# The final two adjacency chunks of the last strip are loaded, split and multiplied in bank-sized pieces

A Trainium2 kernel in raw Bass, reviewed for correctness before it was run.

## The reference

~~~python
import numpy as np
import jax
import jax.numpy as jnp
def _softmax(x, axis=-1):
    return jax.nn.softmax(x, axis=axis)
def _gelu(x):
    return jax.nn.gelu(x, approximate=True)
def _silu(x):
    return jax.nn.silu(x)
def _sigmoid(x):
    return jax.nn.sigmoid(x)
def _layernorm(x, axis=-1, eps=1e-05):
    m = jnp.mean(x, axis=axis, keepdims=True)
    v = jnp.var(x, axis=axis, keepdims=True)
    return (x - m) / jnp.sqrt(v + eps)
def _scatter_add(tgt, idx, src, axis=0):
    return tgt.at[idx].add(src)
def _segment_sum(src, seg, n):
    return jax.ops.segment_sum(src, seg, n)
kernel_name = 'mk_adj_preln_d1_adj_r2_75d04e'
def setup_inputs(seed: int=0):
    np.random.seed(seed)
    _w = jnp.asarray
    def _rec_inputs():
        import jax
        import jax.numpy as jnp
        _gk = jax.random.key(seed)
        x = -0.0005207 + 1.001 * jax.random.normal(jax.random.fold_in(_gk, 1), (8192, 128), jnp.float32)
        _a = jax.random.bernoulli(jax.random.fold_in(_gk, 2), 0.000488281, (8192, 8192))
        _a = jnp.logical_or(_a, jnp.eye(8192, dtype=bool))
        _af = _a.astype(jnp.float32)
        _af = _af * jax.random.uniform(jax.random.fold_in(_gk, 3), (8192, 8192), jnp.float32, 0.05, 1)
        adj = _af
        return (x, adj)
    x, adj = _rec_inputs()
    def _L0_gnn_setup():
        import jax, jax.numpy as jnp
        import numpy as np
        N = 8192
        F_IN = 128
        F_OUT = 128
        key = jax.random.key(seed)
        k1, k2, k3, k4 = jax.random.split(key, 4)
        x = jax.random.normal(k1, (N, F_IN), dtype=jnp.float32)
        adj = jax.random.uniform(k2, (N, N), dtype=jnp.float32)
        bound = 1.0 / np.sqrt(2 * F_IN)
        W = jax.random.uniform(k3, (F_OUT, 2 * F_IN), minval=-bound, maxval=bound, dtype=jnp.float32)
        b = jax.random.uniform(k4, (F_OUT,), minval=-bound, maxval=bound, dtype=jnp.float32)
        return {'x': x, 'adj': adj, 'W': W, 'b': b}
    _L0_gnn_all = _L0_gnn_setup()
    _L0_gnn_in = {k: v for k, v in _L0_gnn_all.items() if k in ('W', 'b')}
    del _L0_gnn_all
    return {'x': x, 'adj': adj, 'L0_gnn_W': _L0_gnn_in['W'], 'L0_gnn_b': _L0_gnn_in['b']}
def reference(x, adj, L0_gnn_W, L0_gnn_b):
    import jax
    import jax.numpy as jnp
    def _L0_gnn_ref(x, adj, W, b):
        import jax, jax.numpy as jnp
        import numpy as np
        N = 8192
        F_IN = 128
        F_OUT = 128
        neigh = adj @ x
        W_self = W[:, :F_IN]
        W_neigh = W[:, F_IN:]
        return x @ W_self.T + neigh @ W_neigh.T + b
    h = jnp.maximum(_layernorm(x, axis=-1), 0.0)
    x = x + _L0_gnn_ref(h, adj, L0_gnn_W, L0_gnn_b)
    return x
_drawn_inputs = setup_inputs
def setup_inputs(seed=0):
    import zlib
    import numpy as np
    out = dict(_drawn_inputs(seed))
    spreads = {}
    factors = {}
    for name, (base, spread) in spreads.items():
        noise = np.random.default_rng([zlib.crc32(name.encode()), seed]).standard_normal(out[name].shape)
        drawn = base * np.exp(spread * noise) if base else spread * noise
        out[name] = jnp.asarray(drawn.astype(out[name].dtype))
    for name, factor in factors.items():
        out[name] = (out[name] * factor).astype(out[name].dtype)
    return out
~~~

## The kernel before

This version passed the check below.

~~~python
from contextlib import ExitStack
import concourse.bass as bass
from concourse import mybir
F32 = mybir.dt.float32
F32R = mybir.dt.float32r
ALU = mybir.AluOpType
ACT = mybir.ActivationFunctionType
P = 128
N = 8192
D = 128
EPS = 1e-5
BANK = 512
TILES = N // P
CHUNK = 2048
PER = CHUNK // BANK
GROUPS = TILES // PER
WIDE = CHUNK // BANK
STRIP_CHUNKS = TILES // PER
CHUNKS = TILES + (GROUPS - WIDE) * STRIP_CHUNKS
UNROLL = 3
BODY = UNROLL * STRIP_CHUNKS
LOOP_START = WIDE + 2
LAST = GROUPS - 1
ROUNDS = (LAST - LOOP_START) // UNROLL
RAW = 6
HI = 3
LO = 2
STAGES = 2
SLOTS = 3
HALF = BANK // 2
assert BODY % RAW == BODY % HI == BODY % LO == UNROLL % SLOTS == 0 and LOOP_START + ROUNDS * UNROLL == LAST
STATS = [(0, 4, None, 4), (4, 8, 0, 4), (8, 16, 1, 4), (16, 32, 3, 2), (32, 48, 11, 1), (48, 64, 27, 1)]
def gathered(i):
    a, b, first, rate = STATS[i]
    return first + (b - a) // rate - 1
def rooted(i):
    return gathered(i) + (1 if i == 1 else 2)
def inverted(i):
    return gathered(i) + (1 if i == 1 else 3)
assert all(inverted(i) < STATS[i][0] - 2 or i == 1 for i in range(1, len(STATS)))
def first_chunk(strip):
    return TILES + (strip - WIDE) * STRIP_CHUNKS
def bank_of(strip):
    return strip if strip < WIDE else WIDE + (strip - WIDE) % SLOTS
def graph_layer(nc, x, adj, w_t, bias, out):
    with ExitStack() as ctx:
        def sb(name, shape, dt=F32):
            return ctx.enter_context(nc.sbuf_tensor(name, shape, dt))
        def sem(name):
            return ctx.enter_context(nc.semaphore(name))
        base = sb("base", [P, TILES, D])
        h_hi = sb("h_hi", [P, TILES, D], F32R)
        h_lo = sb("h_lo", [P, TILES, D], F32R)
        raw = sb("raw", [P, RAW, CHUNK])
        a_hi = sb("a_hi", [P, HI, CHUNK], F32R)
        a_lo = sb("a_lo", [P, LO, CHUNK], F32R)
        h = sb("h", [P, STAGES, PER, D])
        h_t = sb("h_t", [P, PER * P])
        strip_sb = sb("strip_sb", [P, SLOTS, BANK])
        w_self = sb("w_self", [P, D])
        w_neigh = sb("w_neigh", [P, D])
        bias_rows = sb("bias_rows", [P, D])
        identity = sb("identity", [P, P])
        moments = sb("moments", [P, TILES, 6])
        mean_var = sb("mean_var", [P, TILES, 2])
        var_eps = sb("var_eps", [P, TILES])
        std = sb("std", [P, TILES])
        guess = sb("guess", [P, TILES])
        scratch = sb("scratch", [P, TILES])
        rstd = sb("rstd", [P, TILES])
        shift = sb("shift", [P, TILES])
        psum = [ctx.enter_context(nc.psum_tensor(f"bank{i}", [P, BANK], F32)) for i in range(8)]
        half_ps = psum[0:2]
        turned_ps = psum[6]
        self_ps = psum[7]
        x_loaded = [sem(f"x_loaded{i}") for i in range(len(STATS))]
        consts_loaded = sem("consts_loaded")
        raw_loaded = [sem(f"raw_loaded{i}") for i in range(RAW)]
        out_stored = [sem(f"out_stored{i}") for i in range(SLOTS)]
        identity_zero = sem("identity_zero")
        identity_ready = sem("identity_ready")
        moments_ready = sem("moments_ready")
        mean_var_ready = sem("mean_var_ready")
        var_ready = sem("var_ready")
        std_ready = sem("std_ready")
        newton_step = sem("newton_step")
        norm_ready = sem("norm_ready")
        h_ready = sem("h_ready")
        h_hi_ready = sem("h_hi_ready")
        h_lo_ready = sem("h_lo_ready")
        turned = sem("turned")
        h_t_ready = sem("h_t_ready")
        self_done = sem("self_done")
        self_added = sem("self_added")
        bias_added = sem("bias_added")
        hi_ready = sem("hi_ready")
        lo_ready = sem("lo_ready")
        chunk_used = sem("chunk_used")
        neigh_ready = sem("neigh_ready")
        projected = sem("projected")
        out_ready = sem("out_ready")
        piece_loaded = [sem(f"piece_loaded{i}") for i in range(PER)]
        half_neigh_ready = sem("half_neigh_ready")
        half_projected = sem("half_projected")
        half_out_ready = sem("half_out_ready")
        half_stored = sem("half_stored")
        block = ctx.enter_context(nc.Block())
        @block.sync
        def _(sp):
            def load_x(i):
                a, b, _, _ = STATS[i]
                sp.dma_start(base[:, a:b, :], x[:, a:b, :]).then_inc(x_loaded[i], 16)
            def load_chunk(c, slot, wait):
                if wait:
                    sp.wait_ge(lo_ready, c - RAW + 1)
                sp.dma_start(raw[:, slot, :], adj[c, :, :]).then_inc(raw_loaded[slot], 16)
            def strip_loads(strip, r, chunks):
                for k in range(chunks):
                    n = first_chunk(strip) + k
                    load_chunk(r * BODY + n, n % RAW, True)
            load_x(0)
            for c in range(TILES):
                load_chunk(c, c % RAW, c >= RAW)
                for i in range(1, len(STATS)):
                    if c == max(0, STATS[i][2] - 1):
                        load_x(i)
            for strip in range(WIDE, LOOP_START):
                strip_loads(strip, 0, STRIP_CHUNKS)
            with sp.Fori(0, ROUNDS) as r:
                for u in range(UNROLL):
                    strip_loads(LOOP_START + u, r, STRIP_CHUNKS)
            strip_loads(LAST, 0, STRIP_CHUNKS - 1)
            sp.wait_ge(lo_ready, CHUNKS - RAW)
            for n in range(PER):
                piece = slice(n * BANK, (n + 1) * BANK)
                sp.dma_start(raw[:, (CHUNKS - 1) % RAW, piece], adj[CHUNKS - 1, :, piece]).then_inc(piece_loaded[n], 16)
            for n in range(2):
                sp.wait_ge(half_out_ready, n + 1)
                half = slice(n * HALF, (n + 1) * HALF)
                sp.dma_start(out[LAST, :, half], strip_sb[:, LAST % SLOTS, half]).then_inc(half_stored, 16)
            for slot in range(SLOTS):
                sp.wait_ge(out_stored[slot], 16 * len(range(slot, LAST, SLOTS)))
            sp.wait_ge(half_stored, 2 * 16)
        @block.gpsimd
        def _(pool):
            nc.gpsimd.memset(identity[:], 0.0).then_inc(identity_zero, 1)
            pool.wait_ge(identity_zero, 1)
            nc.gpsimd.affine_select(out=identity[:], in_=identity[:], compare_op=ALU.not_equal, fill=1.0,
                                    base=0, pattern=[[-1, P]], channel_multiplier=1).then_inc(identity_ready, 1)
            def store(strip, slot):
                pool.wait_ge(out_ready, strip + 1)
                pool.dma_start(out[strip, :, :], strip_sb[:, slot, :]).then_inc(out_stored[slot], 16)
            for strip in range(LOOP_START):
                store(strip, strip % SLOTS)
            with pool.Fori(0, ROUNDS) as r:
                for u in range(UNROLL):
                    store(r * UNROLL + (LOOP_START + u), (LOOP_START + u) % SLOTS)
        @block.scalar
        def _(act):
            act.dma_start(w_self[:], w_t[0:D, :]).then_inc(consts_loaded, 16)
            act.dma_start(w_neigh[:], w_t[D:2 * D, :]).then_inc(consts_loaded, 16)
            act.dma_start(bias_rows[:], bias.to_broadcast([P, D])).then_inc(consts_loaded, 16)
            def split_hi(c, raw_slot, loads, hi_slot, wait):
                act.wait_ge(raw_loaded[raw_slot], loads)
                if wait:
                    act.wait_ge(chunk_used, c - HI + 1)
                nc.scalar.copy(a_hi[:, hi_slot, :], raw[:, raw_slot, :]).then_inc(hi_ready, 1)
            def root(i):
                a, b, _, _ = STATS[i]
                act.wait_ge(var_ready, i + 1)
                nc.scalar.activation(std[:, a:b], var_eps[:, a:b], ACT.Sqrt).then_inc(std_ready, 1)
            def normalise(g):
                i = [n for n, (a, b, _, _) in enumerate(STATS) if a <= g * PER < b][0]
                act.wait_ge(norm_ready, i + 1)
                if g >= STAGES:
                    act.wait_ge(turned, g - STAGES + 1)
                    act.wait_ge(h_lo_ready, g - STAGES + 1)
                for n in range(PER):
                    t = g * PER + n
                    last = nc.scalar.activation(h[:, g % STAGES, n, :], base[:, t, :], ACT.Relu,
                                                bias=shift[:, t:t + 1], scale=rstd[:, t:t + 1])
                last.then_inc(h_ready, 1)
                act.wait_ge(h_ready, g + 1)
                nc.scalar.copy(h_hi[:, g * PER:(g + 1) * PER, :], h[:, g % STAGES, :, :]).then_inc(h_hi_ready, 1)
            def bring_h_t(g):
                act.wait_ge(turned, g + 1)
                if g:
                    act.wait_ge(self_done, g)
                nc.scalar.copy(h_t[:], turned_ps[:]).then_inc(h_t_ready, 1)
            def bring_neigh(slot, bank, chunks, stores):
                act.wait_ge(chunk_used, chunks)
                if stores is not None:
                    act.wait_ge(out_stored[slot], stores)
                nc.scalar.copy(strip_sb[:, slot, :], psum[bank][:]).then_inc(neigh_ready, 1)
            root(0)
            normalise(0)
            for c in range(TILES):
                split_hi(c, c % RAW, 16 * (c // RAW + 1), c % HI, c >= HI)
                g, step = divmod(c, PER)
                for i in range(1, len(STATS)):
                    if c == rooted(i):
                        root(i)
                if step == 2 and g + 1 < GROUPS:
                    normalise(g + 1)
                if step == 3:
                    bring_h_t(g)
            def strip_splits(strip, r, chunks):
                for k in range(chunks):
                    n = first_chunk(strip) + k
                    split_hi(r * BODY + n, n % RAW, r * (16 * BODY // RAW) + 16 * (n // RAW + 1), n % HI, True)
                    if strip == WIDE:
                        if 4 <= k < 3 + WIDE:
                            bring_neigh((k - 4) % SLOTS, bank_of(k - 4), TILES, None)
                        if k == 11:
                            bring_neigh((strip - 1) % SLOTS, bank_of(strip - 1), TILES, 16)
                    elif k == 4:
                        bring_neigh((strip - 1) % SLOTS, bank_of(strip - 1), r * BODY + first_chunk(strip),
                                    r * 16 + 16 * ((strip - 1) // SLOTS))
            for strip in range(WIDE, LOOP_START):
                strip_splits(strip, 0, STRIP_CHUNKS)
            with act.Fori(0, ROUNDS) as r:
                for u in range(UNROLL):
                    strip_splits(LOOP_START + u, r, STRIP_CHUNKS)
            strip_splits(LAST, 0, STRIP_CHUNKS - 1)
            act.wait_ge(chunk_used, CHUNKS - HI)
            for n in range(PER):
                piece = slice(n * BANK, (n + 1) * BANK)
                act.wait_ge(piece_loaded[n], 16)
                nc.scalar.copy(a_hi[:, (CHUNKS - 1) % HI, piece], raw[:, (CHUNKS - 1) % RAW, piece]).then_inc(hi_ready, 1)
            act.wait_ge(out_stored[LAST % SLOTS], 16 * (LAST // SLOTS))
            act.wait_ge(chunk_used, CHUNKS)
            for n in range(2):
                half = slice(n * HALF, (n + 1) * HALF)
                nc.scalar.copy(strip_sb[:, LAST % SLOTS, half], psum[bank_of(LAST)][:, half]).then_inc(half_neigh_ready, 1)
        @block.vector
        def _(dve):
            def split_lo(c, raw_slot, hi_slot, lo_slot, wait):
                dve.wait_ge(hi_ready, c + 1)
                if wait:
                    dve.wait_ge(chunk_used, c - LO + 1)
                nc.vector.tensor_tensor(a_lo[:, lo_slot, :], raw[:, raw_slot, :],
                                        a_hi[:, hi_slot, :].bitcast(F32), ALU.subtract).then_inc(lo_ready, 1)
            def gather(a, b):
                for t in range(a, b):
                    last = nc.vector.bn_stats(moments[:, t, :], base[:, t, :])
                last.then_inc(moments_ready, b - a)
                dve.wait_ge(moments_ready, b)
                for t in range(a, b):
                    last = nc.vector.bn_aggr(mean_var[:, t, :], moments[:, t, :])
                last.then_inc(mean_var_ready, b - a)
            def add_eps(i):
                a, b, _, _ = STATS[i]
                dve.wait_ge(mean_var_ready, b)
                nc.vector.tensor_scalar(var_eps[:, a:b], mean_var[:, a:b, 1], EPS, None, ALU.add).then_inc(var_ready, 1)
            def invert(i):
                a, b, _, _ = STATS[i]
                v, y, s = var_eps[:, a:b], guess[:, a:b], scratch[:, a:b]
                dve.wait_ge(std_ready, i + 1)
                nc.vector.reciprocal(y, std[:, a:b]).then_inc(newton_step, 1)
                dve.wait_ge(newton_step, 5 * i + 1)
                nc.vector.tensor_tensor(s, v, y, ALU.mult).then_inc(newton_step, 1)
                dve.wait_ge(newton_step, 5 * i + 2)
                nc.vector.tensor_tensor(s, s, y, ALU.mult).then_inc(newton_step, 1)
                dve.wait_ge(newton_step, 5 * i + 3)
                nc.vector.tensor_scalar(s, s, -0.5, 1.5, ALU.mult, ALU.add).then_inc(newton_step, 1)
                dve.wait_ge(newton_step, 5 * i + 4)
                nc.vector.tensor_tensor(rstd[:, a:b], y, s, ALU.mult).then_inc(newton_step, 1)
                dve.wait_ge(newton_step, 5 * i + 5)
                nc.vector.scalar_tensor_tensor(out=shift[:, a:b], in0=mean_var[:, a:b, 0], scalar=-1.0,
                                               in1=rstd[:, a:b], op0=ALU.mult, op1=ALU.mult).then_inc(norm_ready, 1)
            def normalised_lo(g):
                dve.wait_ge(h_hi_ready, g + 1)
                tiles = slice(g * PER, (g + 1) * PER)
                nc.vector.tensor_tensor(h_lo[:, tiles, :], h[:, g % STAGES, :, :], h_hi[:, tiles, :].bitcast(F32),
                                        ALU.subtract).then_inc(h_lo_ready, 1)
            def add_self(g):
                dve.wait_ge(self_done, g + 1)
                rows = base[:, g * PER:(g + 1) * PER, :]
                nc.vector.tensor_tensor(rows, self_ps[:].rearrange("p (t d) -> p t d", t=PER), rows,
                                        ALU.add).then_inc(self_added, 1)
            def add_bias(strip):
                rows = base[:, bass.ds(strip * PER, PER), :]
                nc.vector.tensor_tensor(rows, rows, bias_rows[:].rearrange("p (t d) -> p t d", t=1)
                                        .to_broadcast([P, PER, D]), ALU.add).then_inc(bias_added, 1)
            def add_up(strip, slot, bank):
                dve.wait_ge(projected, strip + 1)
                dve.wait_ge(bias_added, strip + 1)
                tiles = base[:, bass.ds(strip * PER, PER), :]
                nc.vector.tensor_tensor(strip_sb[:, slot, :].rearrange("p (t d) -> p t d", t=PER),
                                        psum[bank][:].rearrange("p (t d) -> p t d", t=PER),
                                        tiles, ALU.add).then_inc(out_ready, 1)
            dve.wait_ge(x_loaded[0], 16)
            gather(*STATS[0][:2])
            add_eps(0)
            invert(0)
            normalised_lo(0)
            for c in range(TILES):
                split_lo(c, c % RAW, c % HI, c % LO, c >= LO)
                g, step = divmod(c, PER)
                for i in range(1, len(STATS)):
                    a, b, first, rate = STATS[i]
                    if first <= c <= gathered(i):
                        if c == first:
                            dve.wait_ge(x_loaded[i], 16)
                        gather(a + (c - first) * rate, a + (c - first + 1) * rate)
                    if c == gathered(i):
                        add_eps(i)
                    if c == inverted(i):
                        invert(i)
                if step == 2 and g + 1 < GROUPS:
                    normalised_lo(g + 1)
                if step == 2 and g:
                    add_self(g - 1)
            def strip_splits(strip, r, chunks):
                for k in range(chunks):
                    n = first_chunk(strip) + k
                    split_lo(r * BODY + n, n % RAW, n % HI, n % LO, True)
                    if strip == WIDE:
                        if k == 3:
                            add_self(GROUPS - 1)
                            dve.wait_ge(consts_loaded, 16 * 3)
                            dve.wait_ge(self_added, GROUPS)
                        if 3 <= k < 3 + WIDE:
                            add_bias(k - 3)
                        if 7 <= k < 6 + WIDE:
                            add_up(k - 7, (k - 7) % SLOTS, bank_of(k - 7))
                        if k == 14:
                            add_up(strip - 1, (strip - 1) % SLOTS, bank_of(strip - 1))
                    elif k == 5:
                        add_bias(r * UNROLL + (strip - 1))
                    elif k == 7:
                        add_up(r * UNROLL + (strip - 1), (strip - 1) % SLOTS, bank_of(strip - 1))
                    if strip == LAST and k == 9:
                        add_bias(strip)
            for strip in range(WIDE, LOOP_START):
                strip_splits(strip, 0, STRIP_CHUNKS)
            with dve.Fori(0, ROUNDS) as r:
                for u in range(UNROLL):
                    strip_splits(LOOP_START + u, r, STRIP_CHUNKS)
            strip_splits(LAST, 0, STRIP_CHUNKS - 1)
            dve.wait_ge(chunk_used, CHUNKS - LO)
            for n in range(PER):
                piece = slice(n * BANK, (n + 1) * BANK)
                dve.wait_ge(hi_ready, CHUNKS + n)
                nc.vector.tensor_tensor(a_lo[:, (CHUNKS - 1) % LO, piece], raw[:, (CHUNKS - 1) % RAW, piece],
                                        a_hi[:, (CHUNKS - 1) % HI, piece].bitcast(F32), ALU.subtract).then_inc(lo_ready, 1)
            dve.wait_ge(bias_added, GROUPS)
            for n in range(2):
                half = slice(n * HALF, (n + 1) * HALF)
                dve.wait_ge(half_projected, n + 1)
                nc.vector.tensor_tensor(strip_sb[:, LAST % SLOTS, half], half_ps[n][:, half],
                                        base[:, LAST * PER + n * PER // 2:LAST * PER + (n + 1) * PER // 2, :]
                                        .rearrange("p t d -> p (t d)"), ALU.add).then_inc(half_out_ready, 1)
        @block.tensor
        def _(pe):
            def products(c, hi_slot, lo_slot, terms):
                pe.wait_ge(hi_ready, c + 1)
                for n, (tile, bank, first, _) in enumerate(terms):
                    nc.tensor.matmul(bank[:], h_hi[:, tile, :], a_hi[:, hi_slot, n * BANK:(n + 1) * BANK],
                                     start=first, stop=False)
                for n, (tile, bank, _, _) in enumerate(terms):
                    nc.tensor.matmul(bank[:], h_lo[:, tile, :], a_hi[:, hi_slot, n * BANK:(n + 1) * BANK],
                                     start=False, stop=False)
                pe.wait_ge(lo_ready, c + 1)
                for n, (tile, bank, _, last) in enumerate(terms):
                    mm = nc.tensor.matmul(bank[:], h_hi[:, tile, :], a_lo[:, lo_slot, n * BANK:(n + 1) * BANK],
                                          start=False, stop=last)
                mm.then_inc(chunk_used, 1)
            def turn(g):
                pe.wait_ge(h_ready, g + 1)
                if g:
                    pe.wait_ge(h_t_ready, g)
                for t in range(PER):
                    last = nc.tensor.transpose(turned_ps[:, t * P:(t + 1) * P], h[:, g % STAGES, t, :], identity[:])
                last.then_inc(turned, 1)
            def self_term(g):
                pe.wait_ge(h_t_ready, g + 1)
                if g:
                    pe.wait_ge(self_added, g)
                for t in range(PER):
                    last = nc.tensor.matmul(self_ps[:, t * D:(t + 1) * D], h_t[:, t * P:(t + 1) * P], w_self[:],
                                            start=True, stop=True)
                last.then_inc(self_done, 1)
            def project(strip, slot, bank):
                pe.wait_ge(neigh_ready, strip + 1)
                for t in range(PER):
                    last = nc.tensor.matmul(psum[bank][:, t * D:(t + 1) * D],
                                            strip_sb[:, slot, t * P:(t + 1) * P], w_neigh[:], start=True, stop=True)
                last.then_inc(projected, 1)
            pe.wait_ge(identity_ready, 1)
            turn(0)
            pe.wait_ge(consts_loaded, 16 * 3)
            pe.wait_ge(h_hi_ready, 1)
            pe.wait_ge(h_lo_ready, 1)
            for c in range(TILES):
                g, step = divmod(c, PER)
                if step == 0:
                    pe.wait_ge(h_hi_ready, g + 1)
                    pe.wait_ge(h_lo_ready, g + 1)
                products(c, c % HI, c % LO, [(c, psum[bank_of(s)], c == 0, c == TILES - 1) for s in range(WIDE)])
                if step == 3:
                    self_term(g)
                    if g + 1 < GROUPS:
                        turn(g + 1)
            def strip_products(strip, r, chunks, bank_wait):
                if bank_wait:
                    pe.wait_ge(out_ready, r * UNROLL + (strip - SLOTS + 1))
                for k in range(chunks):
                    n = first_chunk(strip) + k
                    products(r * BODY + n, n % HI, n % LO, [(t, psum[bank_of(strip)], t == 0, t == TILES - 1)
                                                            for t in range(k * PER, (k + 1) * PER)])
                    if strip == WIDE:
                        if 4 <= k < 3 + WIDE:
                            project(k - 4, (k - 4) % SLOTS, bank_of(k - 4))
                        if k == 11:
                            project(strip - 1, (strip - 1) % SLOTS, bank_of(strip - 1))
                    elif k == 4:
                        project(r * UNROLL + (strip - 1), (strip - 1) % SLOTS, bank_of(strip - 1))
            for strip in range(WIDE, LOOP_START):
                strip_products(strip, 0, STRIP_CHUNKS, False)
            with pe.Fori(0, ROUNDS) as r:
                for u in range(UNROLL):
                    strip_products(LOOP_START + u, r, STRIP_CHUNKS, LOOP_START + u >= WIDE + SLOTS)
            strip_products(LAST, 0, STRIP_CHUNKS - 1, True)
            bank = psum[bank_of(LAST)]
            for n in range(PER):
                tile, piece = TILES - PER + n, slice(n * BANK, (n + 1) * BANK)
                pe.wait_ge(hi_ready, CHUNKS + n)
                nc.tensor.matmul(bank[:], h_hi[:, tile, :], a_hi[:, (CHUNKS - 1) % HI, piece], start=False, stop=False)
                nc.tensor.matmul(bank[:], h_lo[:, tile, :], a_hi[:, (CHUNKS - 1) % HI, piece], start=False, stop=False)
                pe.wait_ge(lo_ready, CHUNKS + n)
                mm = nc.tensor.matmul(bank[:], h_hi[:, tile, :], a_lo[:, (CHUNKS - 1) % LO, piece],
                                      start=False, stop=(n == PER - 1))
            mm.then_inc(chunk_used, 1)
            for n in range(2):
                pe.wait_ge(half_neigh_ready, n + 1)
                for t in range(n * PER // 2, (n + 1) * PER // 2):
                    mm = nc.tensor.matmul(half_ps[n][:, t * D:(t + 1) * D], strip_sb[:, LAST % SLOTS, t * P:(t + 1) * P],
                                          w_neigh[:], start=True, stop=True)
                mm.then_inc(half_projected, 1)
def kernel(x, adj, L0_gnn_W, L0_gnn_b):
    import numpy as np
    import concourse.bacc as bacc
    from concourse.bass_utils import run_bass_kernel_spmd
    x, adj, w, b = np.asarray(x), np.asarray(adj), np.asarray(L0_gnn_W), np.asarray(L0_gnn_b)
    wide = N // GROUPS * WIDE
    arrays = {
        "x": np.ascontiguousarray(x.reshape(TILES, P, D).transpose(1, 0, 2)),
        "adj": np.concatenate([
            adj[:wide].T.reshape(TILES, P, CHUNK),
            adj[wide:].reshape(GROUPS - WIDE, BANK, STRIP_CHUNKS, PER, P).transpose(0, 2, 4, 3, 1)
            .reshape(CHUNKS - TILES, P, CHUNK),
        ]),
        "w_t": np.ascontiguousarray(w.T),
        "bias": b.reshape(1, D),
    }
    nc = bacc.Bacc("TRN2", target_bir_lowering=False, num_devices=1)
    aps = {name: nc.dram_tensor(name + "_in", a.shape, F32, kind="ExternalInput").ap() for name, a in arrays.items()}
    out = nc.dram_tensor("out", (GROUPS, P, PER * D), F32, kind="ExternalOutput").ap()
    graph_layer(nc, aps["x"], aps["adj"], aps["w_t"], aps["bias"], out)
    r = run_bass_kernel_spmd(nc, [{name + "_in": a for name, a in arrays.items()}], core_ids=[0])
    return r.results[0]["out"].reshape(GROUPS, P, PER, D).transpose(0, 2, 1, 3).reshape(N, D)
~~~

## The change

The previous version cut only the very last adjacency chunk into four 512-column pieces, so that load, high/low split and matmul could overlap at the tail. This version applies the same treatment to the last `PIECED = 2` chunks. One list, `PIECES`, drives the sync, scalar, vector and tensor queues. Each piece has its own load semaphore, and `hi_ready` and `lo_ready` count pieces rather than chunks once the tail begins. The aim is a shorter drain after the last bytes arrive from DRAM.

~~~diff
--- before.py
+++ after.py
@@ -20,8 +20,10 @@
 UNROLL = 3
 BODY = UNROLL * STRIP_CHUNKS
 LOOP_START = WIDE + 2
 LAST = GROUPS - 1
+PIECED = 2
+PIECES = [(c, n, slice(n * BANK, (n + 1) * BANK)) for c in range(CHUNKS - PIECED, CHUNKS) for n in range(PER)]
 ROUNDS = (LAST - LOOP_START) // UNROLL
 RAW = 6
 HI = 3
 LO = 2
@@ -98,9 +100,9 @@
         chunk_used = sem("chunk_used")
         neigh_ready = sem("neigh_ready")
         projected = sem("projected")
         out_ready = sem("out_ready")
-        piece_loaded = [sem(f"piece_loaded{i}") for i in range(PER)]
+        piece_loaded = [sem(f"piece_loaded{i}") for i in range(len(PIECES))]
         half_neigh_ready = sem("half_neigh_ready")
         half_projected = sem("half_projected")
         half_out_ready = sem("half_out_ready")
         half_stored = sem("half_stored")
@@ -128,13 +130,12 @@
                 strip_loads(strip, 0, STRIP_CHUNKS)
             with sp.Fori(0, ROUNDS) as r:
                 for u in range(UNROLL):
                     strip_loads(LOOP_START + u, r, STRIP_CHUNKS)
-            strip_loads(LAST, 0, STRIP_CHUNKS - 1)
-            sp.wait_ge(lo_ready, CHUNKS - RAW)
-            for n in range(PER):
-                piece = slice(n * BANK, (n + 1) * BANK)
-                sp.dma_start(raw[:, (CHUNKS - 1) % RAW, piece], adj[CHUNKS - 1, :, piece]).then_inc(piece_loaded[n], 16)
+            strip_loads(LAST, 0, STRIP_CHUNKS - PIECED)
+            for m, (c, _, piece) in enumerate(PIECES):
+                sp.wait_ge(lo_ready, c - RAW + 1)
+                sp.dma_start(raw[:, c % RAW, piece], adj[c, :, piece]).then_inc(piece_loaded[m], 16)
             for n in range(2):
                 sp.wait_ge(half_out_ready, n + 1)
                 half = slice(n * HALF, (n + 1) * HALF)
                 sp.dma_start(out[LAST, :, half], strip_sb[:, LAST % SLOTS, half]).then_inc(half_stored, 16)
@@ -220,14 +221,13 @@
                 strip_splits(strip, 0, STRIP_CHUNKS)
             with act.Fori(0, ROUNDS) as r:
                 for u in range(UNROLL):
                     strip_splits(LOOP_START + u, r, STRIP_CHUNKS)
-            strip_splits(LAST, 0, STRIP_CHUNKS - 1)
-            act.wait_ge(chunk_used, CHUNKS - HI)
-            for n in range(PER):
-                piece = slice(n * BANK, (n + 1) * BANK)
-                act.wait_ge(piece_loaded[n], 16)
-                nc.scalar.copy(a_hi[:, (CHUNKS - 1) % HI, piece], raw[:, (CHUNKS - 1) % RAW, piece]).then_inc(hi_ready, 1)
+            strip_splits(LAST, 0, STRIP_CHUNKS - PIECED)
+            for m, (c, _, piece) in enumerate(PIECES):
+                act.wait_ge(chunk_used, c - HI + 1)
+                act.wait_ge(piece_loaded[m], 16)
+                nc.scalar.copy(a_hi[:, c % HI, piece], raw[:, c % RAW, piece]).then_inc(hi_ready, 1)
             act.wait_ge(out_stored[LAST % SLOTS], 16 * (LAST // SLOTS))
             act.wait_ge(chunk_used, CHUNKS)
             for n in range(2):
                 half = slice(n * HALF, (n + 1) * HALF)
@@ -336,15 +336,14 @@
                 strip_splits(strip, 0, STRIP_CHUNKS)
             with dve.Fori(0, ROUNDS) as r:
                 for u in range(UNROLL):
                     strip_splits(LOOP_START + u, r, STRIP_CHUNKS)
-            strip_splits(LAST, 0, STRIP_CHUNKS - 1)
-            dve.wait_ge(chunk_used, CHUNKS - LO)
-            for n in range(PER):
-                piece = slice(n * BANK, (n + 1) * BANK)
-                dve.wait_ge(hi_ready, CHUNKS + n)
-                nc.vector.tensor_tensor(a_lo[:, (CHUNKS - 1) % LO, piece], raw[:, (CHUNKS - 1) % RAW, piece],
-                                        a_hi[:, (CHUNKS - 1) % HI, piece].bitcast(F32), ALU.subtract).then_inc(lo_ready, 1)
+            strip_splits(LAST, 0, STRIP_CHUNKS - PIECED)
+            for m, (c, _, piece) in enumerate(PIECES):
+                dve.wait_ge(chunk_used, c - LO + 1)
+                dve.wait_ge(hi_ready, CHUNKS - PIECED + m + 1)
+                nc.vector.tensor_tensor(a_lo[:, c % LO, piece], raw[:, c % RAW, piece],
+                                        a_hi[:, c % HI, piece].bitcast(F32), ALU.subtract).then_inc(lo_ready, 1)
             dve.wait_ge(bias_added, GROUPS)
             for n in range(2):
                 half = slice(n * HALF, (n + 1) * HALF)
                 dve.wait_ge(half_projected, n + 1)
@@ -420,19 +419,20 @@
                 strip_products(strip, 0, STRIP_CHUNKS, False)
             with pe.Fori(0, ROUNDS) as r:
                 for u in range(UNROLL):
                     strip_products(LOOP_START + u, r, STRIP_CHUNKS, LOOP_START + u >= WIDE + SLOTS)
-            strip_products(LAST, 0, STRIP_CHUNKS - 1, True)
+            strip_products(LAST, 0, STRIP_CHUNKS - PIECED, True)
             bank = psum[bank_of(LAST)]
-            for n in range(PER):
-                tile, piece = TILES - PER + n, slice(n * BANK, (n + 1) * BANK)
-                pe.wait_ge(hi_ready, CHUNKS + n)
-                nc.tensor.matmul(bank[:], h_hi[:, tile, :], a_hi[:, (CHUNKS - 1) % HI, piece], start=False, stop=False)
-                nc.tensor.matmul(bank[:], h_lo[:, tile, :], a_hi[:, (CHUNKS - 1) % HI, piece], start=False, stop=False)
-                pe.wait_ge(lo_ready, CHUNKS + n)
-                mm = nc.tensor.matmul(bank[:], h_hi[:, tile, :], a_lo[:, (CHUNKS - 1) % LO, piece],
-                                      start=False, stop=(n == PER - 1))
-            mm.then_inc(chunk_used, 1)
+            for m, (c, n, piece) in enumerate(PIECES):
+                tile = TILES - len(PIECES) + m
+                pe.wait_ge(hi_ready, CHUNKS - PIECED + m + 1)
+                nc.tensor.matmul(bank[:], h_hi[:, tile, :], a_hi[:, c % HI, piece], start=False, stop=False)
+                nc.tensor.matmul(bank[:], h_lo[:, tile, :], a_hi[:, c % HI, piece], start=False, stop=False)
+                pe.wait_ge(lo_ready, CHUNKS - PIECED + m + 1)
+                mm = nc.tensor.matmul(bank[:], h_hi[:, tile, :], a_lo[:, c % LO, piece],
+                                      start=False, stop=(tile == TILES - 1))
+                if n == PER - 1:
+                    mm.then_inc(chunk_used, 1)
             for n in range(2):
                 pe.wait_ge(half_neigh_ready, n + 1)
                 for t in range(n * PER // 2, (n + 1) * PER // 2):
                     mm = nc.tensor.matmul(half_ps[n][:, t * D:(t + 1) * D], strip_sb[:, LAST % SLOTS, t * P:(t + 1) * P],
~~~

## The check

The check is the build for the chip, then a run in the instruction-level simulator with its race detector on. The run must end, and the outputs must be finite and agree with the reference within bounds. The ways it can end:

A. it passes
B. a data race: two accesses to the same memory (SBUF, PSUM or DRAM) that nothing orders, a PSUM bank conflict among them
C. a semaphore race: a wait that different increments can meet, or an increment or clear that is not ordered with a wait and can change what the wait sees
D. deadlock or hang: instructions wait on each other for ever, whether the build finds the cycle, the simulator stops, or the run times out
E. NaN or inf turns up in an output or on the way
F. wrong values: finite, but they differ from the reference by more than the check allows
G. a read of memory that was never written or still holds another tile's data, or an access out of bounds
H. the build refuses the kernel: no space, an operand or instruction that the hardware rules do not allow, or a check of the builder such as low-precision accumulation
I. the chip stops the program with an error

## The review, before the run

**Constants.** `TILES` = 64, `PER` = 4, `GROUPS` = 16, `CHUNKS` = 64 + 12·16 = 256. `LAST` = 15 and `first_chunk(LAST)` = 240. `PIECES` holds eight entries: chunks 254 and 255, with n = 0..3 for each. The four calls with `STRIP_CHUNKS - PIECED` = 14 stop after chunk 253 on every queue, so no chunk is skipped or done twice.

**Side work in the last strip.** The hooks that apply to `LAST` sit at k = 4, 5, 7 and 9, all below 14. The hooks at k = 11 and 14 belong to `strip == WIDE` only. `bias_added` therefore still reaches 16, and `projected`, `out_ready` and `neigh_ready` are unchanged.

**`hi_ready` and `lo_ready`.** Both stand at 254 after chunk 253, and piece m raises each to 255 + m. DVE and PE wait for `CHUNKS - PIECED + m + 1` = 255 + m, which is exact for m = 0..7. ACT alone increments `hi_ready` and DVE alone increments `lo_ready`. Both totals end at 262, and no other wait reads the inflated range as a chunk count. The sync waits in the tail are for 249 and 250, which are whole-chunk counts.

**`chunk_used`.** It is 254 after chunk 253. `if n == PER - 1` gives 255 after chunk 254 and 256 after chunk 255. ACT's final `wait_ge(chunk_used, CHUNKS)` is met only after the last matmul. Omitting the increment for chunk 254 would have hung here, but it is present.

**`raw` reuse.** Chunk 254 uses slot 2, last held by chunk 248, and the wait is `lo_ready >= 249`. Chunk 255 uses slot 3, last held by 249, and the wait is 250. A finished DVE split implies that ACT's copy of the same chunk finished, so both readers are covered.

**`a_hi` reuse.** Chunk 254 uses slot 2, last held by 251, and the wait is `chunk_used >= 252`. Chunk 255 uses slot 0, last held by 252, and the wait is 253. PE waits for `lo_ready` before the matmul that increments `chunk_used`, so DVE's read of the old `a_hi` is covered too.

**`a_lo` reuse.** Chunk 254 uses slot 0, last held by 252, and the wait is 253. Chunk 255 uses slot 1, last held by 253, and the wait is 254. Both are exact.

**Load semaphores.** `piece_loaded` now has `len(PIECES)` = 8 members, and each receives one increment of 16. That avoids two transfers in flight sharing a count. About 50 semaphores exist in total, against the 256 on the core, of which some are reserved. DVE's read of `raw` is ordered behind the load through ACT's copy and `hi_ready`. Pieces within a slot are disjoint column ranges, as in the old tail.

**Deadlock.** The furthest look-ahead is DVE on chunk 255 waiting for `chunk_used` 254. PE posts that after chunk 253, which needs no piece. ACT needs at most 253 and sync at most 250. Sync issues all eight loads before it waits for `half_out_ready`. No cycle exists.

**Indices and accumulation.** `tile = TILES - len(PIECES) + m` runs 56..63, while `strip_products` covers tiles 0..55. For this strip the host layout places tile k·4 + n in columns n·512 of chunk 240 + k. Chunk 254 is k = 14, giving tiles 56..59, which matches. Tile 0 opens the group with `start=True`, all later matmuls use `start=False`, and `stop` is set only at tile 63. All three product terms remain.

**PSUM.** The strip uses bank 6. Its entry wait `out_ready >= 13` and the later half-bank projection into banks 0 and 1 are untouched.

**Build.** Shapes, dtypes and the bitcast match the old piece code. The module-level comprehension uses names already defined above it.

The least trusted place is the mixed unit of `hi_ready` and `lo_ready` in the tail, since a wait left in chunk units would be met too early. Every wait there was recounted and none is off.

Chances: A 95%, B 1.5%, C 1%, D 1%, E 0.2%, F 0.6%, G 0.2%, H 0.4%, I 0.1%.

Forecast: A

## The result

The version passed the check.

## Which parts matter

Each of these was run through the same check:

- the change without its part at lines 132 to 136 (from `strip_loads(LAST, 0, STRIP_CHUNKS - 1)`) of the kernel before: deadlocked ("DeadlockException: Deadlock detected! / simulate(): machine quiescent with 42 timeline(s) still parked — deadlock: /   core 0 I-1586: parked on SemWait { wait: SyncWait { sync_type: semaphore, id: 142, ant_name: Some("piece_loaded4"), wait_mode: sem_ge_imm, wait_value: Some(16), wait_reg: None }, receive_overhead_ns: 8 }")
- the change without its part at lines 224 to 229 (from `strip_splits(LAST, 0, STRIP_CHUNKS - 1)`) of the kernel before: deadlocked ("DeadlockException: Deadlock detected! / simulate(): machine quiescent with 41 timeline(s) still parked — deadlock: /   core 0 I-1582: parked on SemWait { wait: SyncWait { sync_type: semaphore, id: 109, ant_name: Some("raw_loaded2"), wait_mode: sem_ge_imm, wait_value: Some(688), wait_reg: None }, receive_overhead_ns: 4 }")
- the change without its part at lines 424 to 434 (from `strip_products(LAST, 0, STRIP_CHUNKS - 1, True)`) of the kernel before: failed with a data race ("RaceCondition: Single-core race (core 0) / READ(a_hi) without proper synchronization with prior op WRITE(a_hi) which is Activation instruction #376, but this READ is only synchronized with Activation instructions through #375. / Prior Instruction I-1586 : ACT TensorCopy wait:S[piece_loaded1]>=16 out=[dt.float32r@a_hi_set+4608:[[6144, 128], [1, 512]]] in=[dt.float32@raw_set+4608:[[12288, 128], [1, 512]]]  update:S[hi_ready]++1")

## Why

**Units of `hi_ready` and `lo_ready`.** This was the riskiest place. Both stand at 254 after chunk 253. From there one increment means one 512-column piece.

DVE and PE wait with `CHUNKS - PIECED + m + 1`, which is 255 + m. That is exactly the value ACT's copy of piece m posts to `hi_ready`. PE's `lo_ready` wait uses the same number, and DVE posts it.

The run without the PE part shows the cost of leaving one engine in the old unit:
- There `strip_products(LAST, 0, STRIP_CHUNKS - 1, True)` reaches chunk 254.
- `products` waits `hi_ready >= 255` and then reads all four column blocks of the slot.
- The reported write is `a_hi_set+4608`, and 4608 = 2·2048 + 512. That is slot 2, columns 512 to 1023, or piece 1 of chunk 254.
- The writer waits on `piece_loaded1`. The read is ordered only through the instruction before it, #375, which by the code is the copy of piece 0.

The message does not print the reader's engine. By the code it is PE, because DVE's read of piece 1 waits for 256.

**Load semaphores, sync side.** `PIECES` has eight entries, and sync posts `piece_loaded[m]` once per entry. In the run without the sync part, the old code loads chunk 254 whole into `raw_loaded[2]` and posts only `piece_loaded[0]` to `[3]`, for chunk 255.

ACT's tail loop then passes m = 0..3 on increments that belong to another chunk and parks at m = 4. That is the reported `piece_loaded4`. Nothing in sync's list, before or after its `half_out_ready` wait, ever posts that semaphore. The missing increment causes the stop, not a reversed order. Whether the early reads of slot 2 would also be called a race is not shown.

**Load semaphores, ACT side.** In the run without the ACT part, ACT's last `split_hi` in `strip_splits` handles chunk 254. It waits for 16·(254 // 6 + 1) = 688 on `raw_loaded2`, the value in the message. The whole-chunk loads into slot 2 are chunks 2, 8, …, 248. Those are 42 loads, or 672. Sync loads chunk 254 through `piece_loaded`, so 688 never comes.

**Slot reuse.** Each wait names the previous holder of the slot:
- `raw`: `sp.wait_ge(lo_ready, c - RAW + 1)` gives 249 and 250, for chunks 248 and 249.
- `a_hi`: `act.wait_ge(chunk_used, c - HI + 1)` gives 252 and 253.
- `a_lo`: `dve.wait_ge(chunk_used, c - LO + 1)` gives 253 and 254.

The sync waits stay in whole chunks because 250 does not exceed 254. With `PIECED = 7`, chunk 249 would itself be pieced. A wait for 250 would then be met after one of its four pieces (by count, not run).

**`chunk_used`.** The line `if n == PER - 1:` posts once per chunk, so the count ends at 256. Without the increment for chunk 254 it would end at 255, and ACT's `act.wait_ge(chunk_used, CHUNKS)` would never be met (not run).

**Tile index.** `tile = TILES - len(PIECES) + m` gives 56 to 63, which continues from the 0 to 55 of `strip_products`. The old base `TILES - PER` with m in place of n would run past tile 63 (not run).

**Not settled.** No run left out the DVE part or the constants. No run tried a single wait off by one. Those rest on counting alone, together with the pass of the whole.

## On a chip

The pass says nothing about speed. By the Trainium skill's DMA page a transfer carries a roughly fixed cost of about 2 µs, and each piece is 128 × 512 × 4 bytes = 256 KiB where the whole chunk was 1 MiB, so whether eight small loads shorten the tail is open until measured. Correct ordering on a chip rests on the code's waits; no chip run was shown.

## The review in hindsight

The review was right. The deciding step was its recount of the tail in the new unit: "piece m raises each to 255 + m. DVE and PE wait for `CHUNKS - PIECED + m + 1` = 255 + m, which is exact for m = 0..7." It named "the mixed unit of `hi_ready` and `lo_ready`" as least trusted, with the reason that "a wait left in chunk units would be met too early". The run without the PE part failed in exactly that way, on piece 1 of chunk 254.

The check that the four calls with `STRIP_CHUNKS - PIECED` = 14 "stop after chunk 253 on every queue" also proved to carry weight. Each of the three runs puts one queue back to 15 while the others stay at 14, and each fails.

One gap is small. The review found the sync waits safe because 249 and 250 are whole-chunk counts, but did not say that this bounds `PIECED` at `RAW`.

## What to carry to other kernels

When a semaphore changes its unit partway, from whole chunks to pieces, recount every wait on it on every engine. One consumer left in the old unit can wake after the first piece and race with the second, as in the run without the PE part. When work moves from one load semaphore to another, producer and consumer must switch on the same chunk; both runs that moved only one side deadlocked on a count nobody posts.
